# A change to a kernel

A Trainium2 kernel in raw Bass. Each change is traced through the code before it is run; then its result is given, and at the end why.

## The inputs

From the reference program:

~~~python
kernel_name = 'mk_gnn_resnorm_d2_gnn_r16_1a518b'
~~~

The reference program's inputs, by name, type and shape:

~~~text
x: float32 [6250, 128]
src: int32 [106250]
dst: int32 [106250]
edge_attr_32: float32 [106250, 32]
edge_type_2: int32 [106250]
edge_type_8: int32 [106250]
edge_weight: float32 [106250]
L0_gnn_Wq: float32 [128, 128]
L0_gnn_Wk: float32 [128, 128]
L0_gnn_Wv: float32 [128, 128]
L0_gnn_rel_q: float32 [2, 128]
L0_gnn_rel_k: float32 [2, 128]
L0_gnn_rel_v: float32 [2, 128]
L0_gnn_Wt: float32 [32, 128]
L0_gnn_bt: float32 [128]
L0_gnn_Wd1: float32 [2, 64]
L0_gnn_bd1: float32 [64]
L0_gnn_Wd2: float32 [64, 8]
L0_gnn_bd2: float32 [8]
L0_gnn_decay_scale: float32 [8]
L0_gnn_c_mag: float32 []
L0_gnn_hyp_beta: float32 [8]
L0_gnn_logit_alpha: float32 [8]
L0_gnn_Wo: float32 [128, 128]
L0_gnn_bo: float32 [128]
L0_gnn_g1: float32 [128]
L0_gnn_be1: float32 [128]
L0_gnn_g2: float32 [128]
L0_gnn_be2: float32 [128]
L0_gnn_Wf1: float32 [128, 512]
L0_gnn_bf1: float32 [512]
L0_gnn_Wf2: float32 [512, 128]
L0_gnn_bf2: float32 [128]
L1_gnn_task_embedding: float32 [128]
L1_gnn_W_src: float32 [128, 128]
L1_gnn_b_src: float32 [128]
L1_gnn_W_dst: float32 [128, 128]
L1_gnn_b_dst: float32 [128]
L1_gnn_edge_emb: float32 [8, 128]
L1_gnn_att: float32 [4, 32]
L1_gnn_W_out: float32 [128, 128]
L1_gnn_b_out: float32 [128]
L1_gnn_norm_w: float32 [128]
L1_gnn_norm_b: float32 [128]
L1_gnn_W_film: float32 [128, 256]
L1_gnn_b_film: float32 [256]
~~~

## The kernel

This version passes the check below. Parts that the changes do not touch are left out, as marked.

~~~python
import math
from contextlib import ExitStack
import numpy as np
import concourse.bass as bass
from concourse import mybir
F32 = mybir.dt.float32
BF16 = mybir.dt.bfloat16
I32 = mybir.dt.int32
ALU = mybir.AluOpType
ACT = mybir.ActivationFunctionType
AX = mybir.AxisListType
ET = mybir.EngineType
P = 128
D = 128
BN = 120
NT = P - BN
G = 16
QS = 4
GROUPS = 4
BIG = 1e30
H0, H1 = 8, 4
# ... lines 22 to 26 left out
RQ = 16
JB = 3
W0, W1 = D + H0, D + H1
R0 = 3 * D + H0
LQ0, RQ0, LAG0, NQN = 4, 12, 7, 2
GB = 4
# ... lines 33 to 35 left out
    def __init__(self, sem, per, credit=0):
        self.sem, self.per, self.credit = sem, per, credit
    def at(self, g, k):
        return g * self.per + (self.credit + k)
class Chain:
    def __init__(self, eng, sem, base=0):
        self.eng, self.sem, self.base, self.n = eng, sem, base, 0
    def did(self, ins):
        self.n += 1
        ins.then_inc(self.sem, 1)
    def settle(self, but=0):
        self.eng.wait_ge(self.sem, self.base + (self.n - but))
# ... lines 48 to 50 left out
def apart(eng, passed):
    eng.sem_inc(passed, 1)
# ... lines 53 to 85 left out
class Kept:
    def __init__(self, nc, ctx, io, sz):
        self.io, self.sz = io, sz
        S, nbp = sz.steps, sz.nbp
        def sb(name, shape, dt=F32):
            return ctx.enter_context(nc.sbuf_tensor(name, shape, dt))
        self.tile_block = sb("tile_block", [2, S], I32)
        self.iden = sb("iden", [P, P])
# ... lines 94 to 104 left out
        self.qm = self.big[:, 0:nbp * 256].rearrange("p (b c) -> p b c", c=256)
# ... lines 106 to 152 left out
def stage(nc, ctx, prefix, retired=None):
    def sb(name, shape, dt=F32):
        return ctx.enter_context(nc.sbuf_tensor(f"{prefix}_{name}", shape, dt))
    def pb(name, shape, dt=F32):
        return ctx.enter_context(nc.psum_tensor(f"{prefix}_{name}", shape, dt))
    def sem(name):
        s = ctx.enter_context(nc.semaphore(f"{prefix}_{name}"))
        if retired is not None:
            retired.append(s.num)
        return s
    return sb, pb, sem
# ... lines 164 to 178 left out
def prepare(nc, k, ctx):
    io, sz = k.io, k.sz
    T, S, NB = sz.tiles, sz.steps, sz.nb
    C = S // P if S % P == 0 else S // P + 1
    sb, pb, sem = stage(nc, ctx, "pre", k.retired)
# ... lines 184 to 190 left out
    count = cut([P, T])
# ... lines 192 to 215 left out
    loaded, ident, vec, vdone, pool, sched, late, act_s = (sem(n) for n in (
# ... lines 217 to 259 left out
    def on_gpsimd(pl, more):
        nc.gpsimd.memset(k.iden[:, :], 0.0).then_inc(ident, 1)
        nc.gpsimd.iota(io_i[:, :], pattern=[[1, P]], base=0, channel_multiplier=0).then_inc(pool, 1)
        nc.gpsimd.iota(stepno_i[:, :], pattern=[[P, C]], base=0, channel_multiplier=1).then_inc(pool, 1)
        nc.gpsimd.memset(k.wd1[:, :], 0.0).then_inc(ident, 1)
        pl.wait_ge(ident, 2)
        nc.gpsimd.affine_select(out=k.iden[:, :], in_=k.iden[:, :], compare_op=ALU.not_equal, fill=1.0,
                                base=0, pattern=[[-1, P]], channel_multiplier=1).then_inc(pool, 1)
        more(pl)
        pl.wait_ge(typed, 2)
        nc.gpsimd.partition_all_reduce(tall[:, :], tmax[:, :], P, bass.bass_isa.ReduceOp.max).then_inc(pool, 1)
# ... lines 271 to 273 left out
    def on_vector(dve):
        v = Chain(dve, vec)
        V = nc.vector
# ... lines 277 to 283 left out
        dve.sem_inc(typed, 1)
        v(V.tensor_reduce(tmax[:, :], typesf[:, :], AX.X, ALU.max))
        dve.sem_inc(typed, 1)
# ... lines 287 to 290 left out
        dve.sem_inc(denominator, 1)
# ... lines 292 to 320 left out
        dve.sem_inc(vdone, 1)
# ... lines 322 to 330 left out
        dve.sem_inc(type_rows, 1)
        dve.sem_inc(vdone, 1)
# ... lines 333 to 335 left out
def edge_rows(nc, k, ctx, both_i, bno, scheduled, banks):
    io, sz = k.io, k.sz
    S = sz.steps
    C = S // P
    NX = sz.joins
    sb, pb, sem = stage(nc, ctx, "er", k.retired)
# ... lines 342 to 362 left out
    count, begin, gap, dgap, zero, junk = (sb(m, [P, sz.etiles]) for m in ("count", "begin", "gap", "dgap", "zero", "junk"))
# ... lines 364 to 369 left out
    vec, edge_major, ent_out, rows_done, ends_in, sched2, out, sched2_out, turned, kept, numbered = (sem(m) for m in (
        "vec", "edge_major", "ent_out", "rows_done", "ends_in", "sched2", "out", "sched2_out", "turned", "kept", "numbered"))
    emptied = sem("emptied")
    def on_gpsimd(pl):
        pl.wait_ge(scheduled, 1)
        for c in range(C):
            nc.gpsimd.indirect_dma_start(
                meta[:, c, :], None, io["meta"],
                bass.IndirectOffsetOnAxis(ap=both_i[:, 0, c:c + 1], axis=0)).then_inc(k.meta_in, 16)
        nc.gpsimd.iota(no_i[:, :], pattern=[[0, 1]], base=0, channel_multiplier=1).then_inc(numbered, 1)
        pl.wait_ge(k.meta_in, 16 * C)
    def on_vector(dve):
        V = nc.vector
# ... lines 383 to 399 left out
        dve.sem_inc(rows_done, 1)
# ... lines 401 to 404 left out
        v.settle(but=2)
# ... lines 406 to 415 left out
        dve.sem_inc(kept, 1)
# ... lines 417 to 424 left out
        dve.sem_inc(rows_done, 1)
# ... lines 426 to 447 left out
        dve.sem_inc(sched2, 1)
# ... lines 449 to 455 left out
    def on_tensor(pe):
# ... lines 457 to 464 left out
    def on_sync(sp):
# ... lines 466 to 491 left out
        sp.sem_inc(emptied, 1)
    return dict(sync=on_sync, gpsimd=on_gpsimd, vector=on_vector, tensor=on_tensor, emptied=emptied, edge_major=edge_major)
def tables0(nc, k, ctx):
    io, sz = k.io, k.sz
    NBP, T = sz.nbp, sz.tiles
# ... lines 497 to 500 left out
    XT, FT = 6, 4
    sb, pb, sem = stage(nc, ctx, "tab", k.retired)
    qm = k.qm
# ... lines 504 to 519 left out
    decay = [cut([P, P]) for u in range(FT)]
# ... lines 521 to 528 left out
    vec, toact, fract, prepared, spread_w = (sem(m) for m in ("vec", "toact", "fract", "prepared", "spread_w"))
# ... lines 530 to 538 left out
    def early(sp):
        for a in range(2):
            sp.dma_start(wd2[a * HID:(a + 1) * HID, :], io["L0_gnn_Wd2"]).then_inc(mlp_in, 16)
        for to, w in ((bdv, "bd2"), (dsv, "decay_scale")):
            sp.dma_start(to[:, :], io["L0_gnn_" + w].partition_broadcast(TG), allow_slow_non_contiguous=True).then_inc(mlp_in, 16)
# ... lines 544 to 551 left out
    def on_sync(sp):
        sp.dma_start(qm[BN:P, :, :], bc(k.d_typerows, 1, NBP)).then_inc(type_rows_in, 16)
# ... lines 554 to 582 left out
    def on_gpsimd(pl):
        pl.wait_ge(toact, 1)
        for c in range(C):
# ... lines 586 to 591 left out
            nc.gpsimd.indirect_dma_start(
                by_step[c % 2], None, k.d_tile_decay[0:last * TG, :],
                bass.IndirectOffsetOnAxis(ap=k.step_tile[:, c:c + 1], axis=0)).then_inc(k.decays_in[c % 2], 16)
    def first_vector(dve):
        V = nc.vector
# ... lines 597 to 605 left out
        dve.sem_inc(spread_w, 1)
        return v
    def norms(dve, v):
        V = nc.vector
# ... lines 610 to 618 left out
        dve.sem_inc(toact, 1)
# ... lines 620 to 624 left out
        dve.sem_inc(toact, 1)
# ... lines 626 to 634 left out
        dve.sem_inc(scaled_w, 1)
    def scales(dve, v):
        V = nc.vector
# ... lines 638 to 652 left out
    def rows(dve, emptied):
        V = nc.vector
# ... lines 655 to 666 left out
    def on_scalar(act, typet_out, emptied):
        A = nc.scalar
# ... lines 669 to 700 left out
        for j in range(NGR):
# ... lines 702 to 705 left out
            for b in blocks(j):
# ... lines 707 to 709 left out
                A.copy(qm[0:BN, b, 0:D], pq[b % 2][0:BN, 0:D]).then_inc(q_kept, 1)
# ... lines 711 to 719 left out
            A.activation(decay[j % FT], th[j % 2][:, :], ACT.Exp, scale=dsv[:, :]).then_inc(done, 1)
# ... lines 721 to 730 left out
    def on_tensor(pe, edges, edge_major):
        M = nc.tensor.matmul
# ... lines 733 to 743 left out
        for j in range(NGR):
# ... lines 745 to 763 left out
            for t in range(8):
                p, q = t // QS, t % QS
                last = M(p_d[j % 2][:, 0:P], w2[:, t, :], hid[j % 2][p][:, q * P:(q + 1) * P], start=(t == 0), stop=(t == 7))
            last.then_inc(raw, 1)
    return dict(early=early, weights=weights, sync=on_sync, first_gpsimd=first_gpsimd, gpsimd=on_gpsimd, first_vector=first_vector, norms=norms, scales=scales,
                rows=rows, scalar=on_scalar, tensor=on_tensor, banks=[*pq, *pkv])
def front(nc, k):
    with ExitStack() as ctx:
# ... lines 772 to 775 left out
        with nc.Block() as block:
# ... lines 777 to 791 left out
            def _(dve):
# ... lines 793 to 797 left out
                tab["rows"](dve, er["emptied"])
# ... lines 799 to 805 left out
def load_steps(nc, k, eng, which, s0, quads):
# ... lines 807 to 809 left out
    _, vals = nc.values_load_multi_w_load_instructions(
        k.tile_block[which:which + 1, bass.ds(s0, n)], engines=(eng,), min_val=0,
        max_val=(k.sz.nb if which else k.sz.tiles) - 1, skip_runtime_bounds_check_because="clamped where it is worked out")
    return vals
def nth0(i, c, per=1, plus=0):
    v = c * per + plus
    return v if i is None else i * (RQ0 * per) + v
def edges0(nc, k):
    io, sz = k.io, k.sz
    NBP, S, T = sz.nbp, sz.steps, sz.tiles
    W = W0
    NQUAD = S // QS
    GS = LQ0 * QS
    BQ = 1
    with ExitStack() as ctx:
        sb, pb, sem = stage(nc, ctx, "e0", k.retired)
        qm, acc = k.qm, k.acc0
        rows = Carve(k.pair)([P, RQ0 * QS, R0])
        node = [sb(f"node{u}", [P, NQN * QS * P], BF16) for u in range(3)]
        gate = [sb(f"gate{u}", [P, P + 1]) for u in range(3)]
        decay = [sb(f"decay{u}", [P, P]) for u in range(3)]
        feat = [sb(f"feat{u}", [P, P]) for u in range(6)]
        idx = [sb(f"idx{u}", [P, GS], I32) for u in range(3)]
        oht = [sb(f"oht{u}", [P, QS * P]) for u in range(3)]
        oh = [sb(f"oh{u}", [P, QS, R_LAST + 1]) for u in range(2)]
        bound = [sb(f"bound{u}", [P, BQ * QS, W]) for u in range(3)]
        lg = [sb(f"lg{u}", [P, H0, GS]) for u in range(3)]
        d2 = [sb(f"d2{u}", [P, GS]) for u in range(3)]
        dist = sb("dist", [P, GS])
        far = sb("far", [P, H0, GS])
        scaled_l = sb("scaled_l", [P, P])
        fwd = sb("fwd", [P, P])
        top = [sb(f"top{u}", [P, P]) for u in range(2)]
        below = sb("below", [P, P])
# ... lines 844 to 861 stand in the diff
        vec = sem("vec")
        def live(i, c):
            return i is not None or 0 <= c < sz.quads
        def group(i, c, per=1, plus=0):
            v = c // LQ0 * per + plus
            return v if i is None else i * (RQ0 // LQ0 * per) + v
        def slot(i, c, ring, per):
            v = per * (c // ring + 1)
# ... lines 870 to 873 left out
        with nc.Block() as block:
            @block.sync
            def _(sp):
                tiles = {}
                def load_group(i, c):
# ... lines 879 to 882 left out
                    sp.dma_start(gate[u][:, :], k.d_gate[bass.ds(g * GS, GS), :].unsqueeze(0).broadcast_to([H0, GS, P + 1]))\
                        .then_inc(group_in[u], 16)
                    sp.dma_start(decay[u][:, :], k.d_decay[bass.ds(g * GS, GS), :].rearrange("t (h e) -> h t e", h=H0))\
                        .then_inc(group_in[u], 16)
                def load_node(i, c):
                    u = c // NQN % 3
                    if i is not None or c >= 3 * NQN:
                        sp.wait_ge(oht_built, nth0(i, c - 2 * NQN))
                    g = c // NQN if i is None else i * (RQ0 // NQN) + c // NQN
                    for d, a, b in ((k.d_node, 0, BN), (k.d_type2, BN, P)):
                        rows_of = d.rearrange("(g s) e -> g (s e)", s=NQN * QS)[bass.ds(g, 1), :]
                        sp.dma_start(node[u][a:b, :], rows_of.broadcast_to([b - a, NQN * QS * P])).then_inc(node_in[u], 16)
                def load_feat(i, c):
                    if c % 4 == 1 or c == 0:
                        tiles["of"] = load_steps(nc, k, ET.SP, 0, nth0(i, c, QS), 4 if c else 1)
                    if i is not None or c >= 6:
                        sp.wait_ge(times, nth0(i, c - 5))
                    for t in range(2):
                        j = (c - 1) % 4 * QS + t if c else t
                        sp.dma_start(feat[c % 6][t * TE_ROWS:(t + 1) * TE_ROWS, :],
                                     io["edge_attr"][bass.ds(tiles["of"][j], 1), :, :].rearrange("a r e -> (a r) e"))\
# ... lines 904 to 915 left out
                for d, w in ((k.d_bound0, W0), (k.d_bound1, W1)):
                    for c0, c1 in ((0, P - 24), (P - 24, w)):
                        sp.dma_start(d[sz.quads * QS:S, :, c0:c1].rearrange("s k w -> (s k) w"),
                                     k.iden[0:2 * (S - sz.quads * QS), 24:24 + c1 - c0]).then_inc(zeroed, 16)
# ... lines 920 to 925 left out
                chunks = sz.quads // BQ
# ... lines 927 to 929 left out
            def _(pl):
                def gather(i, c):
                    if c % LQ0 == 0:
                        pl.wait_ge(idx_in, group(i, c, 1, 1))
                    if i is not None or c >= RQ0:
                        pl.wait_ge(sums, nth0(i, c - RQ0 + 1, 2))
                    apart(pl, k.passed)
                    for t in range(QS):
                        nc.gpsimd.indirect_dma_start(
                            rows[:, c % RQ0 * QS + t, 0:3 * D], None, k.d_table0,
                            bass.IndirectOffsetOnAxis(ap=idx[c // LQ0 % 3][:, c % LQ0 * QS + t:c % LQ0 * QS + t + 1], axis=0))\
                            .then_inc(rows_in[c % RQ0], 16)
                for c in range(sz.quads):
                    gather(None, c)
            @block.vector
            def _(dve):
                V = nc.vector
# ... lines 947 to 953 stand in the diff
                        dve.wait_ge(node_in[u], slot(i, c, 3 * NQN, 32))
                    if i is not None or c >= 3:
                        dve.wait_ge(points, nth0(i, c - 2))
                    q = c % NQN * QS * P
                    V.tensor_scalar(oht[c % 3][:, :], node[u][:, q:q + QS * P], k.part[:, :], None, ALU.is_equal)\
                        .then_inc(oht_built, 1)
                def emit(i, c):
                    w, a = c - LAG0, c - LAG0 - 2
                    v = Chain(dve, vec, count["base"])
                    r = c % RQ0 * QS
                    key = rows[:, r:r + QS, 0:D]
                    if live(i, a) and (a % 4 == 3 or a == 0):
                        count["blocks"] = load_steps(nc, k, ET.DVE, 1, nth0(i, a, QS), 4 if a % 4 == 3 else 3)
                    def add(t):
                        if not live(i, a):
                            return
# ... lines 970 to 978 stand in the diff
                    maxing = c % LQ0 == 1 and live(i, m1)
# ... lines 980 to 995 stand in the diff
                    if live(i, c + 2):
                        transposed_onehot(i, c + 2)
                    add(2)
                    if live(i, w):
                        if i is not None or w >= 2:
                            dve.wait_ge(sums, nth0(i, w - 1, 2))
                        V.tensor_tensor(oh[w % 2][:, :, :], bc(k.iota[:, 0:R_LAST + 1], 1, QS),
                                        bc(k.code[:, bass.ds(nth0(i, w, QS), QS)], 2, R_LAST + 1), ALU.is_equal)
                    if leveling:
                        u = m // LQ0 % 3
                        dve.wait_ge(rooted, group(i, m, 1, 1))
                        v.did(V.tensor_tensor(far[:, :, :], bc(k.heads[:, 1, :], 2, GS), bc(dist[:, :], 1, H0), ALU.mult))
                    if maxing:
# ... lines 1009 to 1015 stand in the diff
                        r = w % RQ0 * QS
                        val = rows[:, r:r + QS, 2 * D:3 * D].rearrange("p t (h d) -> p t h d", h=H0)
                        V.tensor_tensor(val, val, bc(rows[:, r:r + QS, 3 * D:R0], 3, D // H0), ALU.mult).then_inc(scaled, 1)
                    if leveling:
                        v.settle()
                        v.did(V.tensor_tensor(lg[u][:, :, :], lg[u][:, :, :], far[:, :, :], ALU.add))
                        v.settle()
                        dve.sem_inc(leveled, 1)
                    if maxing:
                        v.settle()
                        v.did(V.tensor_tensor_scan(fwd[:, :], gate[u][:, 0:P], scaled_l[:, :], -3 * BIG, ALU.add, ALU.max))
                    add(3)
                    if maxing:
                        v.settle()
                        mine = top[m1 // LQ0 % 2]
                        if i is not None or m1 >= 2 * LQ0:
                            dve.wait_ge(kept, group(i, m1, 1, -1))
                        v(V.tensor_tensor_scan(mine[:, ::-1], gate[u][:, 1:P + 1][:, ::-1], fwd[:, ::-1], -3 * BIG,
                                               ALU.add, ALU.max))
# ... lines 1035 to 1042 stand in the diff
                    transposed_onehot(None, c)
                for j in range(k.sz.joins):
                    if j % 16 == 0:
                        tiles = load_joins(nc, k, ET.DVE, 0, j, k.sz.etiles)
                    V.tensor_scalar(k.apart[:, j:j + 1], k.joinf[:, j:j + 1], k.entry[:, bass.ds(tiles[j % 16], 1)], None, ALU.subtract)
                whole(emit)
            @block.scalar
            def _(act):
                A = nc.scalar
                def index(i, c):
# ... lines 1053 to 1055 left out
                    A.copy(idx[c // LQ0 % 3][:, :], k.index0[:, bass.ds(nth0(i, c, QS), GS)]).then_inc(idx_in, 1)
                tiles = {}
                def load_feat(i, c):
                    if c % 4 == 1 or c == 0:
                        tiles["of"] = load_steps(nc, k, ET.Activation, 0, nth0(i, c, QS), 4 if c else 1)
                    if i is not None or c >= 6:
                        act.wait_ge(times, nth0(i, c - 5))
                    for t in range(2, QS):
                        j = (c - 1) % 4 * QS + t if c else t
                        act.dma_start(feat[c % 6][t * TE_ROWS:(t + 1) * TE_ROWS, :],
                                      io["edge_attr"][bass.ds(tiles["of"][j], 1), :, :].rearrange("a r e -> (a r) e"))\
                            .then_inc(feat_in[c % 6], 16)
                def emit(i, c):
                    w, m1 = c - LAG0 - 1, c - 3 - LQ0
                    if c % LQ0 == 1 and live(i, c - 1 + 2 * LQ0):
                        index(i, c - 1 + 2 * LQ0)
# ... lines 1072 to 1078 stand in the diff
                            if h == 0 and w % BQ == 0 and (i is not None or w >= 3 * BQ):
                                act.wait_ge(added, nth0(i, w - 2 * BQ))
                                n = w // BQ // 3
                                act.wait_ge(bound_out[w // BQ % 3], 16 * n if i is None else i * (RQ0 // BQ // 3 * 16) + 16 * n)
                            t = w % BQ * QS + 2 * h
                            A.copy(bound[w // BQ % 3][0:R_LAST + 1, t:t + 2, :], p_r[h][0:R_LAST + 1, :, 0:W]).then_inc(evicted, 1)
                    if live(i, w):
                        act.wait_ge(evicted, nth0(i, w + 1, 2))
                        act.dma_start(k.d_bound0[bass.ds(nth0(i, w, QS), QS), :, :].rearrange("s k w -> k s w"),
                                      bound[w % 3][R_FIRST:R_LAST + 1, :, :]).then_inc(bound_out[w % 3], 16)
# ... lines 1089 to 1095 stand in the diff
                        load_feat(i, c + 5)
                    if c % LQ0 == LQ0 - 1 and live(i, c - LQ0 + 1):
                        act.wait_ge(squared, nth0(i, c + 1) if live(i, c) else sz.quads)
                        if i is not None or c >= LQ0:
                            act.wait_ge(leveled, group(i, c))
                        A.activation(dist[:, :], d2[c // LQ0 % 3][:, :], ACT.Sqrt).then_inc(rooted, 1)
                    if c % LQ0 == 1 and live(i, c - 1 - LQ0):
                        g = c - 1 - LQ0
                        act.wait_ge(maxed, group(i, g, 1, 1))
                        if i is not None or g >= LQ0:
                            act.wait_ge(back, group(i, g))
                        A.activation(ext[:, :], below[:, :], ACT.Exp).then_inc(exps, 1)
                        A.copy(k.tops[:, bass.ds(group(i, g), 1), :], top[g // LQ0 % 2][:, 0:P:P - 1].unsqueeze(1)).then_inc(kept, 1)
# ... lines 1109 to 1114 left out
            def _(pe):
                M = nc.tensor.matmul
                held = {}
                pe.wait_ge(weights_in, 16 * QS)
                def edge(i, c):
                    if c % 4 == 1 or c == 0:
                        held["blocks"] = load_steps(nc, k, ET.PE, 1, nth0(i, c, QS), 4 if c else 1)
                    of = [held["blocks"][(c - 1) % 4 * QS + t if c else t] for t in range(QS)]
# ... lines 1123 to 1143 stand in the diff
                    if live(i, w):
                        pe.wait_ge(scaled, nth0(i, w + 1))
                        for h in range(2):
                            if i is not None or w >= 1:
                                pe.wait_ge(evicted, nth0(i, w, 2, h - 1))
                            for t in range(2 * h, 2 * h + 2):
                                last = M(p_r[h][0:R_LAST + 1, t - 2 * h, 0:W], oh[w % 2][:, t, :],
                                         rows[:, w % RQ0 * QS + t, 2 * D:R0], start=True, stop=True)
                            last.then_inc(sums, 1)
                    if live(i, c + 1):
                        edge(i, c + 1)
# ... lines 1155 to 1168 stand in the diff
    def __init__(self, nc, k, ctx):
        self.io, self.k = k.io, k
        NBP = k.sz.nbp
        sb, pb, sem = stage(nc, ctx, "w0")
        self.cols = sb("cols", [P, 8])
        self.wo = sb("wo", [P, D])
        self.wf1 = sb("wf1", [P, FF])
        self.wf2 = sb("wf2", [P, FF // P, D])
# ... lines 1177 to 1183 left out
        self.count = 0
    def load(self, sp):
        io = self.io
        def bring(dst, src):
            sp.dma_start(dst, src, allow_slow_non_contiguous=True).then_inc(self.loaded, 16)
            self.count += 16
# ... lines 1190 to 1202 left out
def nodes0(nc, k, w):
# ... lines 1204 to 1208 left out
    with ExitStack() as ctx:
        sb, pb, sem = stage(nc, ctx, "n0", k.retired)
# ... lines 1211 to 1221 left out
        rd = sb("rd", [BN, NBP, H0])
# ... lines 1223 to 1233 left out
        p_a, p_y1, p_y2, p_y3, p_v, p_o = (pb(m, [P, 512]) for m in ("p_a", "p_y1", "p_y2", "p_y3", "p_v", "p_o"))
        p_f = [pb(f"p_f{u}", [P, 512]) for u in range(2)]
        folded, bias_summed, biased, vec = sem("folded"), sem("bias_summed"), sem("biased"), sem("vec")
# ... lines 1237 to 1255 left out
        with nc.Block() as block:
            @block.sync
            def _(sp):
# ... lines 1259 to 1262 left out
                for t, (b, n) in enumerate(groups):
                    u = t % 2
                    rows = slice(b * BN, (b + n) * BN)
                    sp.wait_ge(x1_made, done(t, "block"))
                    sp.dma_start(k.d_x1[rows, :].rearrange("(b p) d -> p b d", p=BN), x1[u][:, 0:n, :]).then_inc(x1_out[u], 16)
                    sp.wait_ge(rows_made, done(t, "block"))
                    sp.dma_start(k.d_table1[rows, :].rearrange("(b p) d -> p b d", p=BN), srow[u][:, 0:n, :]).then_inc(rows_out[u], 16)
# ... lines 1270 to 1274 left out
            def _(dve):
                V = nc.vector
                v = Chain(dve, vec)
                def norm(t):
# ... lines 1279 to 1281 left out
                    V.tensor_tensor(ag[t % 2][:, 0:n, :].rearrange("p b (h d) -> p b h d", h=H0),
                                    num[:, b:b + n, :].rearrange("p b (h d) -> p b h d", h=H0),
                                    bc(rd[:, b:b + n, :], 3, D // H0), ALU.mult).then_inc(normed, 1)
# ... lines 1285 to 1287 left out
                dve.wait_ge(w.loaded, w.count)
# ... lines 1289 to 1303 left out
                dve.sem_inc(biased, 1)
# ... lines 1305 to 1315 left out
                dve.sem_inc(folded, 1)
# ... lines 1317 to 1320 left out
                dve.sem_inc(biased, 1)
                def scale(t, r, root, p_y, col, to, made):
# ... lines 1323 to 1325 left out
                    V.scalar_tensor_tensor(to[:, 0:m], p_y[:, 0:m], col, r[:, 0:m], ALU.add, ALU.mult).then_inc(made, 1)
                def leave(t):
# ... lines 1328 to 1334 left out
                    for j in range(n):
# ... lines 1336 to 1341 left out
                        dve.sem_inc(rows_made, 1)
# ... lines 1343 to 1352 left out
            def _(act):
                A = nc.scalar
                for it in range(NGR + 3):
                    if at(it):
# ... lines 1357 to 1359 left out
                        A.copy(agt[:, 0:cols(it)], p_a[:, 0:cols(it)]).then_inc(lifted, 1)
# ... lines 1361 to 1376 left out
                    if at(it):
# ... lines 1378 to 1381 left out
                        A.activation(sq1[:, 0:m], p_y1[:, 0:m], ACT.Square, bias=BO).then_inc(squared1, 1)
# ... lines 1383 to 1397 left out
                    if at(it - 1):
                        t = it - 1
                        act.wait_ge(summed2, t + 1)
                        A.activation(sq2[:, 0:cols(t)], p_y2[:, 0:cols(t)], ACT.Square, bias=BF).then_inc(squared2, 1)
                    if at(it - 2):
# ... lines 1403 to 1406 left out
                        A.activation(sq3[:, 0:m], p_y3[:, 0:m], ACT.Square, bias=BE).then_inc(squared3, 1)
# ... lines 1408 to 1414 left out
            def _(pe):
                M = nc.tensor.matmul
# ... lines 1417 to 1426 left out
                for it in range(NGR + 3):
# ... lines 1428 to 1441 left out
                    if at(it - 1):
# ... lines 1443 to 1445 left out
                        for c in range(NC):
                            if t * NC + c >= 2:
                                pe.wait_ge(gelled, t * NC + c - 1)
                            M(p_f[c % 2][:, 0:m], wf1g[:, c * P:(c + 1) * P], h[t % 2][:, 0:m], start=True, stop=True).then_inc(fed, 1)
                    if at(it):
# ... lines 1451 to 1456 left out
                        M(p_y1[:, 0:m], woc[:, :], agt[:, 0:m], start=False, stop=True).then_inc(summed1, 1)
# ... lines 1458 to 1470 left out
                    if at(it):
# ... lines 1472 to 1477 left out
                        M(p_v[:, 0:m], mean[:, :], sq1[:, 0:m], start=True, stop=True).then_inc(var1, 1)
# ... lines 1479 to 1488 left out
                    if at(it - 2):
# ... lines 1490 to 1497 left out
                        M(p_y3[:, 0:m], cg2[:, :], n2[:, 0:m], start=False, stop=True).then_inc(summed3, 1)
                    if at(it - 1):
# ... lines 1500 to 1506 left out
                        M(p_v[:, 0:m], mean[:, :], sq2[:, 0:m], start=True, stop=True).then_inc(var2, 1)
# ... lines 1508 to 1510 left out
def edges1(nc, k):
    io, sz = k.io, k.sz
    NBP, S = sz.nbp, sz.steps
    W = W1
    NQUAD = S // QS
    with ExitStack() as ctx:
        sb, pb, sem = stage(nc, ctx, "e1", k.retired)
# ... lines 1518 to 1520 left out
        rows = cut([P, RQ * QS, W])
        bound = [cut([P, 4 * QS, W]) for u in range(2)]
# ... lines 1523 to 1526 left out
        oht = [sb(f"oht{u}", [P, QS * P]) for u in range(4)]
        oh = [sb(f"oh{u}", [P, QS, R_LAST + 1]) for u in range(2)]
        prod = sb("prod", [P, QS, D])
        lg = [sb(f"lg{u}", [P, H1, LQ * QS]) for u in range(2)]
# ... lines 1531 to 1533 left out
        ext = sb("ext", [P, P])
        p_x = [pb(f"p_x{u}", [P, QS, 256]) for u in range(2)]
        p_r = [pb(f"p_r{u}", [P, 2, 256]) for u in range(2)]
        p_l = pb("p_l", [P, 512])[:, 0:P]
        p_e = pb("p_e", [P, 512])[:, 0:P]
# ... lines 1539 to 1543 left out
        oht_built, x_summed, x_read, scaled = sem("oht_built"), sem("x_summed"), sem("x_read"), sem("scaled")
        turned, maxed, exps, back, spread = sem("turned"), sem("maxed"), sem("exps"), sem("back"), sem("spread")
        sums, evicted, added = sem("sums"), sem("evicted"), sem("added")
        kept, bound_out = sem("kept"), [sem(f"bound_out{u}") for u in range(2)]
        vec = sem("vec")
# ... lines 1549 to 1552 left out
        def live(i, c):
            return i is not None or 0 <= c < sz.quads
        with nc.Block() as block:
            @block.sync
            def _(sp):
                sp.dma_start(index1[:, :], k.d_index1).then_inc(index_in, 16)
                sp.dma_start(att[:, :], io["L1_gnn_att"].rearrange("h d -> (h d)").partition_broadcast(P)).then_inc(att_in, 16)
                def group_in(i, c):
                    u = c // LQ % 2
                    g = c // LQ if i is None else i * 2 + c // LQ
                    if i is not None or c >= 2 * LQ:
                        sp.wait_ge(oht_built, nth(i, c - LQ))
# ... lines 1565 to 1597 left out
            def _(dve):
# ... lines 1599 to 1605 left out
                def transposed_onehot(i, c):
# ... lines 1607 to 1612 left out
                    V.tensor_scalar(oht[c % 4][:, :], node[u][:, q:q + QS * P], k.part[:, :], None, ALU.is_equal).then_inc(oht_built, 1)
                counted = {}
                def emit(i, c):
# ... lines 1616 to 1634 left out
                    if live(i, w):
                        if w % LQ == 0:
                            dve.wait_ge(spread, w // LQ + 1 if i is None else i * 2 + (w // LQ + 1))
                        r = slice(w % RQ * QS, w % RQ * QS + QS)
                        val = rows[:, r, 0:D].rearrange("p t (h d) -> p t h d", h=H1)
                        V.tensor_tensor(val, val, bc(rows[:, r, D:W], 3, D // H1), ALU.mult).then_inc(scaled, 1)
                    if live(i, c):
                        v.settle()
                        V.tensor_tensor(mine.rearrange("p h t -> p t h"), mine.rearrange("p h t -> p t h"),
                                        p_x[c % 2][:, :, D:W], ALU.add).then_inc(x_read, 1)
                    def add(t):
# ... lines 1646 to 1649 left out
                        to = acc[t % 2][:, bass.ds(counted["blocks"][(a - 1) % 4 * QS + t if a else t], 1), :]
# ... lines 1651 to 1672 left out
                    if maxing:
                        if i is not None or m >= LQ:
                            dve.wait_ge(exps, m // LQ if i is None else i * 2 + m // LQ)
                        V.tensor_tensor(below[:, :], p_l[:, :], top[u][:, :], ALU.subtract).then_inc(maxed, 1)
                    if live(i, a):
                        v.settle()
                        dve.sem_inc(added, 1)
# ... lines 1680 to 1685 left out
            def _(act):
                A = nc.scalar
                def index(i, c):
# ... lines 1689 to 1692 left out
                    A.copy(idx[u][:, :], index1[:, bass.ds(nth(i, c, QS), LQ * QS)]).then_inc(idx_in, 1)
                def emit(i, c):
# ... lines 1695 to 1697 left out
                    if c % LQ == 1 and live(i, c - 1 - LQ):
                        m = c - 1 - LQ
                        act.wait_ge(back, m // LQ + 1 if i is None else i * 2 + (m // LQ + 1))
                        r0 = m % RQ * QS
                        A.copy(rows[:, r0:r0 + LQ * QS, D:W], p_e[:, :].rearrange("p (h t) -> p t h", h=H1)).then_inc(spread, 1)
                    if live(i, w):
                        for h in range(2):
                            act.wait_ge(sums, nth(i, w, 2, h + 1))
                            if h == 0 and w % 4 == 0 and (i is not None or w >= 8):
                                act.wait_ge(added, nth(i, w - 4))
# ... lines 1708 to 1710 left out
                            A.copy(bound[w // 4 % 2][0:R_LAST + 1, t:t + 2, :], p_r[h][0:R_LAST + 1, :, 0:W]).then_inc(evicted, 1)
                        if w % 4 == 3 or not live(i, w + 1):
                            n = w % 4 + 1
                            act.wait_ge(evicted, nth(i, w + 1, 2))
                            act.dma_start(k.d_bound1[bass.ds(nth(i, w - n + 1, QS), n * QS), :, :].rearrange("s k w -> k s w"),
                                          bound[w // 4 % 2][R_FIRST:R_LAST + 1, 0:n * QS, :]).then_inc(bound_out[w // 4 % 2], 16)
                    if c % LQ == 0 and live(i, m):
                        act.wait_ge(maxed, m // LQ + 1 if i is None else i * 2 + (m // LQ + 1))
                        if i is not None or m >= LQ:
                            act.wait_ge(back, m // LQ if i is None else i * 2 + m // LQ)
                        A.activation(ext[:, :], below[:, :], ACT.Exp).then_inc(exps, 1)
                        A.copy(k.tops[:, bass.ds(m // LQ if i is None else i * 2 + m // LQ, 1), :],
                               top[m // LQ % 2][:, 0:P:P - 1].unsqueeze(1)).then_inc(kept, 1)
# ... lines 1724 to 1727 left out
            def _(pe):
                M = nc.tensor.matmul
                held = {}
                def edge(i, c):
                    if c % 4 == 1 or c == 0:
                        held["blocks"] = load_steps(nc, k, ET.PE, 1, nth(i, c, QS), 4 if c else 1)
                    pe.wait_ge(oht_built, nth(i, c + 1))
# ... lines 1735 to 1745 left out
                def emit(i, c):
# ... lines 1747 to 1753 left out
                    if c % LQ == 1 and live(i, c - 1 - LQ):
                        m = c - 1 - LQ
                        pe.wait_ge(exps, m // LQ + 1 if i is None else i * 2 + (m // LQ + 1))
                        if i is not None or m >= LQ:
                            pe.wait_ge(spread, m // LQ if i is None else i * 2 + m // LQ)
                        nc.tensor.transpose(p_e[:, :], ext[:, :], k.iden[:, :]).then_inc(back, 1)
# ... lines 1760 to 1776 left out
def join_tiles(nc, k, H, W, LS, d_bound, acc, tag, bring=None):
    sz = k.sz
    S, TE, NJ = sz.steps, sz.etiles, sz.joins
    L = 2 * S
    NG = S // LS
    PB = LS // 4
    with ExitStack() as ctx:
        sb, pb, sem = stage(nc, ctx, f"jt{tag}", k.retired)
# ... lines 1785 to 1796 left out
        ids_in, parts_in, vec, lined, below, exps, turned, shared, built, sums = (sem(m) for m in (
# ... lines 1798 to 1803 left out
        with nc.Block() as block:
            @block.sync
            def _(sp):
                for a, to in ((0, ids), (1, pen)):
                    sp.dma_start(to[:, :], k.d_ent[a].rearrange("s k -> (s k)").partition_broadcast(H)).then_inc(ids_in, 16)
# ... lines 1809 to 1817 left out
            def _(dve):
# ... lines 1819 to 1824 left out
                for b in range(4):
                    dve.wait_ge(lined, b + 1)
                    line = p_line[:, b, 0:PB * 2 * NG].rearrange("h (t g k) -> h t g k", g=NG, k=2)
                    of = slice(b * PB, (b + 1) * PB)
# ... lines 1829 to 1840 left out
                for j in range(NJ):
# ... lines 1842 to 1845 left out
                    to = acc[j % len(acc)][:, bass.ds(blocks[j % 16], 1), :]
# ... lines 1847 to 1856 left out
            def _(pe):
# ... lines 1858 to 1867 left out
                for j in range(NJ):
                    if j % 16 == 0:
                        tiles = load_joins(nc, k, ET.PE, 0, j, TE)
                    if j % JB == 0:
                        pe.wait_ge(built, j + JB)
                        if j >= 3 * JB:
                            pe.wait_ge(vec, adds["from"] + (j - 2 * JB))
# ... lines 1875 to 1878 left out
class Weights1:
    def __init__(self, nc, k, ctx):
        self.io, self.k = k.io, k
        NBP = k.sz.nbp
        sb, pb, sem = stage(nc, ctx, "w1")
# ... lines 1884 to 1892 left out
        self.count = 0
# ... lines 1894 to 1906 left out
def nodes1(nc, k, w):
    io, sz = k.io, k.sz
    NBP = sz.nbp
    W = D + H1
# ... lines 1911 to 1915 left out
    with ExitStack() as ctx:
        sb, pb, sem = stage(nc, ctx, "n1", k.retired)
# ... lines 1918 to 1932 left out
        p_t = [pb(f"p_t{u}", [P, 512]) for u in range(2)]
        p_m = [pb(f"p_m{u}", [P, GB, D]) for u in range(2)]
        p_g = pb("p_g", [P, 512])
        tb, film_mm, toact, th, folded, vec = (sem(m) for m in ("tb", "film_mm", "toact", "th", "folded", "vec"))
        normed, turned, lifted, summed = sem("normed"), sem("turned"), sem("lifted"), sem("summed")
        biased, residual = sem("biased"), sem("residual")
        y_made, squared, root_a, z_made, var_made, root_b, shifts = (
            sem(m) for m in ("y_made", "squared", "root_a", "z_made", "var_made", "root_b", "shifts"))
# ... lines 1941 to 2160 left out
~~~

## The check

Each version is built for the chip and then run in the instruction-level simulator with its race detector on. The run must end, and the outputs must be finite and agree with the reference within bounds. A version can fail by a data race, a semaphore race, a deadlock, NaN or inf, wrong values, a read of memory that it has not written, or a refusal by the build. The simulator fills memory that was never written with NaN and refuses most reads of bytes that still belong to an earlier tile.

## Change 1, to the kernel above

~~~diff
--- before.py
+++ after.py
@@ -844,18 +844,17 @@
         ext = sb("ext", [P, P])
         wbd = sb("wbd", [P, QS, D])
         p_t = pb("p_t", [P, QS, D])
-        p_q = pb("p_q", [P, QS, D])
-        p_m = [pb(f"p_m{u}", [P, QS, D]) for u in range(2)]
+        p_x = [pb(f"p_x{u}", [P, QS, 2 * D]) for u in range(2)]
         p_r = [pb(f"p_r{u}", [P, 2, 256]) for u in range(2)]
-        p_l = pb("p_l", [P, 512])
-        p_e = pb("p_e", [P, 512])
+        p_le = pb("p_le", [P, 512])
+        p_l, p_e = p_le[:, 0:P], p_le[:, 2 * P:3 * P]
         weights_in, ready, idx_in = sem("weights_in"), sem("ready"), sem("idx_in")
         node_in, group_in, bound_out = ([sem(f"{m}{u}") for u in range(3)] for m in ("node_in", "group_in", "bound_out"))
         kept, zeroed = sem("kept"), sem("zeroed")
         feat_in = [sem(f"feat_in{u}") for u in range(6)]
         rows_in = k.gathered0
-        oht_built, times, queries, points = sem("oht_built"), sem("times"), sem("queries"), sem("points")
-        multiplied, squared = sem("multiplied"), sem("squared")
+        oht_built, times, points = sem("oht_built"), sem("times"), sem("points")
+        keyed, multiplied, squared = sem("keyed"), sem("multiplied"), sem("squared")
         rooted, leveled, turned, maxed, exps = sem("rooted"), sem("leveled"), sem("turned"), sem("maxed"), sem("exps")
         back, spread, scaled, sums, evicted, added = (sem(m) for m in (
             "back", "spread", "scaled", "sums", "evicted", "added"))
@@ -947,7 +946,7 @@
                 v = Chain(dve, vec)
                 V.memset(wbd[:, :, :], 0.0).then_inc(ready, 1)
                 v.did(V.memset(acc, 0.0))
-                count = {"base": v.n}
+                count = {"base": v.n, "added": v.n}
                 def transposed_onehot(i, c):
                     u = c // NQN % 3
                     if c % NQN == 0:
@@ -970,9 +969,9 @@
                         if t == 0:
                             dve.wait_ge(evicted, nth0(i, a + 1, 2))
                         to = acc[:, bass.ds(count["blocks"][((a - 3) % 4 if a >= 3 else a) * QS + t], 1), :]
-                        v.settle(but=1 if live(i, c) and t < 3 else 0)
-                        last = V.tensor_tensor(to, to, bound[a // BQ % 3][0:BN, a % BQ * QS + t, :].unsqueeze(1), ALU.add)
-                        v.did(last)
+                        dve.wait_ge(vec, count["added"])
+                        v.did(V.tensor_tensor(to, to, bound[a // BQ % 3][0:BN, a % BQ * QS + t, :].unsqueeze(1), ALU.add))
+                        count["added"] = v.base + v.n
                     m = c - LQ0
                     leveling = c % LQ0 == 0 and live(i, m)
                     m1 = c - 1 - LQ0
@@ -980,16 +979,15 @@
                     if live(i, c):
                         dve.wait_ge(rows_in[c % RQ0], slot(i, c, RQ0, 16 * QS))
                         dve.wait_ge(times, nth0(i, c + 1))
-                        v.did(V.tensor_tensor(key, key, p_t[:, :, :], ALU.add))
+                        V.tensor_tensor(key, key, p_t[:, :, :], ALU.add).then_inc(keyed, 1)
                     add(0)
                     if live(i, c):
-                        v.settle(but=1 if live(i, a) else 0)
-                        dve.wait_ge(queries, nth0(i, c + 1))
-                        v.did(V.tensor_tensor(key, key, p_q[:, :, :], ALU.mult))
+                        dve.wait_ge(keyed, nth0(i, c + 1))
+                        dve.wait_ge(points, nth0(i, c + 1))
+                        V.tensor_tensor(key, key, p_x[c % 2][:, :, 0:D], ALU.mult).then_inc(multiplied, 1)
                     add(1)
                     if live(i, c):
-                        v.settle(but=1 if live(i, a) else 0)
-                        dve.sem_inc(multiplied, 1)
+                        dve.wait_ge(multiplied, nth0(i, c + 1))
                         mine = lg[c // LQ0 % 3][:, :, c % LQ0 * QS:c % LQ0 * QS + QS]
                         v.did(V.tensor_reduce(mine.rearrange("p h t -> p t h"),
                                               key.rearrange("p t (h d) -> p t h d", h=H0), AX.X, ALU.add))
@@ -1009,7 +1007,7 @@
                         u = m1 // LQ0 % 3
                         dve.wait_ge(turned, group(i, m1, 1, 1))
                         dve.wait_ge(group_in[u], slot(i, m1, RQ0, 16 * 2))
-                        v.did(V.tensor_tensor(scaled_l[:, :], p_l[:, 0:P], decay[u][:, :], ALU.mult))
+                        v.did(V.tensor_tensor(scaled_l[:, :], p_l, decay[u][:, :], ALU.mult))
                     if live(i, w):
                         if w % LQ0 == 0:
                             dve.wait_ge(spread, group(i, w, 1, 1))
@@ -1035,8 +1033,8 @@
                         if i is not None or m1 >= LQ0:
                             dve.wait_ge(exps, group(i, m1))
                         V.tensor_tensor(below[:, :], scaled_l[:, :], mine[:, :], ALU.subtract).then_inc(maxed, 1)
-                    v.settle()
                     if live(i, a):
+                        dve.wait_ge(vec, count["added"])
                         dve.sem_inc(added, 1)
                     count["base"] += v.n
                 for c in range(2):
@@ -1072,7 +1070,7 @@
                     if c % LQ0 == 3 and live(i, m1):
                         act.wait_ge(back, group(i, m1, 1, 1))
                         r = m1 % RQ0 * QS
-                        A.copy(rows[:, r:r + GS, 3 * D:R0], p_e[:, 0:P].rearrange("p (h t) -> p t h", h=H0)).then_inc(spread, 1)
+                        A.copy(rows[:, r:r + GS, 3 * D:R0], p_e.rearrange("p (h t) -> p t h", h=H0)).then_inc(spread, 1)
                     if live(i, w):
                         for h in range(2):
                             act.wait_ge(sums, nth0(i, w, 2, h + 1))
@@ -1089,7 +1087,7 @@
                     if live(i, c):
                         act.wait_ge(points, nth0(i, c + 1))
                         for t in range(QS):
-                            last = A.activation(p_m[c % 2][:, t, :], p_m[c % 2][:, t, :], ACT.Square,
+                            last = A.activation(p_x[c % 2][:, t, D:2 * D], p_x[c % 2][:, t, D:2 * D], ACT.Square,
                                                 accum_out=d2[c // LQ0 % 3][:, c % LQ0 * QS + t:c % LQ0 * QS + t + 1])
                         last.then_inc(squared, 1)
                     if live(i, c + 5):
@@ -1123,21 +1121,20 @@
                     r = c % RQ0 * QS
                     pe.wait_ge(feat_in[c % 6], slot(i, c, 6, 16 * QS))
                     if i is not None or c >= 1:
-                        pe.wait_ge(multiplied, nth0(i, c))
+                        pe.wait_ge(keyed, nth0(i, c))
                     M(p_t[:, :, :].rearrange("p t d -> p (t d)"), feat[c % 6][:, :], wbd[:, :, :].rearrange("p t d -> p (t d)"),
                       start=True, stop=True).then_inc(times, 1)
                     pe.wait_ge(oht_built, nth0(i, c + 1))
-                    for t in range(QS):
-                        last = M(p_q[:, t, :], oht[c % 3][:, t * P:(t + 1) * P], qm[:, bass.ds(of[t], 1), 0:D], start=True, stop=True)
-                    last.then_inc(queries, 1)
                     pe.wait_ge(rows_in[c % RQ0], slot(i, c, RQ0, 16 * QS))
                     if i is not None or c >= 2:
                         pe.wait_ge(squared, nth0(i, c - 1))
-                    m = p_m[c % 2]
-                    M(m[:, :, :], k.iden[:, :], rows[:, r:r + QS, D:2 * D], start=True, stop=False)
-                    for t in range(QS):
-                        last = M(m[:, t, :], oht[c % 3][:, t * P:(t + 1) * P], qm[:, bass.ds(of[t], 1), D:2 * D],
-                                 start=False, stop=(t == QS - 1))
+                        pe.wait_ge(multiplied, nth0(i, c - 1))
+                    x = p_x[c % 2]
+                    for h in range(2):
+                        M(x[:, 2 * h:2 * h + 2, D:2 * D], k.iden[:, :], rows[:, r + 2 * h:r + 2 * h + 2, D:2 * D], start=True, stop=True)
+                        for t in range(2 * h, 2 * h + 2):
+                            last = M(x[:, t, :], oht[c % 3][:, t * P:(t + 1) * P], qm[:, bass.ds(of[t], 1), :],
+                                     start=False, stop=True, skip_group_check=True)
                     last.then_inc(points, 1)
                 def emit(i, c):
                     w = c - LAG0 - 1
@@ -1155,14 +1152,14 @@
                     if c % LQ0 == 0 and live(i, c - LQ0):
                         g = c - LQ0
                         pe.wait_ge(leveled, group(i, g, 1, 1))
-                        nc.tensor.transpose(p_l[:, 0:P], lg[g // LQ0 % 3][:, :, :].rearrange("p h t -> p (h t)"), k.iden[:, :])\
+                        nc.tensor.transpose(p_l, lg[g // LQ0 % 3][:, :, :].rearrange("p h t -> p (h t)"), k.iden[:, :])\
                             .then_inc(turned, 1)
                     if c % LQ0 == 2 and live(i, c - 2 - LQ0):
                         g = c - 2 - LQ0
                         pe.wait_ge(exps, group(i, g, 1, 1))
                         if i is not None or g >= LQ0:
                             pe.wait_ge(spread, group(i, g))
-                        nc.tensor.transpose(p_e[:, 0:P], ext[:, :], k.iden[:, :]).then_inc(back, 1)
+                        nc.tensor.transpose(p_e, ext[:, :], k.iden[:, :]).then_inc(back, 1)
                 edge(None, 0)
                 whole(emit)
 class Weights0:
~~~

### Trace

**Step 1. The hunks, in order.**
- H1: `p_q` (1 bank) and `p_m[0..1]` become `p_x[0..1]`, `[P, 4, 256]` fp32. `p_l` and `p_e` become columns 0:128 and 256:384 of one tile `p_le`. `queries` goes, `keyed` is new.
- H2: `count["added"]` is new.
- H3: `add(t)` waits on `vec >= count["added"]` in place of `settle(but=…)`.
- H4: the key add increments `keyed`; the multiply waits on `keyed` and `points`, reads `p_x[c % 2][:, :, 0:D]` and increments `multiplied`; the reduce waits on `multiplied`.
- H5: `scaled_l` reads `p_l`.
- H6: the closing `v.settle()` goes; `added` follows a wait on `count["added"]`.
- H7: ScalarE copies from `p_e`.
- H8: Square works in place on `p_x[c % 2][:, t, D:2 * D]`.
- H9: the `p_t` matmul waits on `keyed`; new matmuls fill `p_x`, guarded by `squared` and `multiplied`.
- H10: the transposes write `p_l` and `p_e`.

**Step 2. PSUM space.** `p_t` 2048 B, `p_x` 2 × 4096 B, `p_r` 2 × 2048 B, `p_le` 2048 B: 16384 B, exactly 8 banks. It fits.

**Step 3. The matmuls into `p_x`.** Each t takes 1024 B, so t = 0, 1 lie in the first bank of the tile and t = 2, 3 in the second. For h = 0 the identity matmul writes fp32 columns 128:256 and 384:512 with `start=True`. The Trainium skill, "PSUM — Partial Sum Buffer", states that such a matmul clears the written-bits of the whole bank on the quadrants it writes, then sets those of its own columns. The following `start=False` matmul on `x[:, 0, :]` overwrites columns 0:128 (bits clear) and adds on 128:256 (bits set). t = 1 behaves alike; h = 1 repeats this in the second bank. No output crosses a bank. `qm` has 256 columns per block, matching the output width. The values equal the old `p_q` and `p_m`. What `skip_group_check` covers in the builder, the Trainium skill does not say.

**Step 4. TensorE against the readers of `p_x`.** With `i = None`, `nth0` returns `c * per + plus`. `edge(2)` rewrites `p_x[0]` after `squared >= 1` and `multiplied >= 1`, the two readers of quad 0. `edge(9)` waits for 8 on both, quad 7 being the last user of `p_x[1]`. The last quad follows the same rule. Both readers wait for `points >= c + 1`, raised by the last matmul. These waits close the question.

**Step 5. The two readers against each other.** Is VectorE's multiply ordered against ScalarE's Square within quad c?
- VectorE: `dve.wait_ge(keyed, c + 1)`, `dve.wait_ge(points, c + 1)`, then it reads `p_x[c % 2][:, :, 0:D]`: columns 0:128 and 256:384 of both banks, 128 partitions.
- ScalarE: `act.wait_ge(points, c + 1)`, then four activations read and write `p_x[c % 2][:, t, D:2 * D]`: columns 128:256 and 384:512 of the same two banks, 128 partitions.

For c = 0: ScalarE's earlier blocks in `emit` (`w = -8`, `m1 = -7`) are not live, so `points >= 1` releases Square. VectorE's waits before the multiply are `rows_in`, `times`, `keyed` and `points`; `add(0)` returns since `a = -9`. None of them is `squared`. ScalarE's wait on `times` comes from TensorE, and it never waits on `multiplied` before Square. Both engines start on the same increment. The same holds for c = 9 and the last quad: `evicted >= 2(a + 1)` covers copies from an older ScalarE `emit` only. The Trainium skill, "PSUM — Partial Sum Buffer", states that two engines on one bank and quadrant collide even on disjoint columns, ScalarE against VectorE included. Before the change `p_q` and `p_m` were separate banks. This is an unordered bank conflict from quad 0 on.

**Step 6. `p_t` under `keyed`.** `edge(c)` rewrites `p_t` after `keyed >= c`, raised by the add of quad c − 1, the only printed reader of `p_t`. `edge(1)` needs 1. The order holds.

**Step 7. The shared bank `p_le`.** For group G the four accesses are: TensorE writes `p_l` (after `leveled >= G + 1`), VectorE reads it (after `turned >= G + 1`), TensorE writes `p_e` (after `exps >= G + 1`), ScalarE reads it (after `back >= G + 1`).
- The `p_l` read precedes the `p_e` write through `v.settle()`, `maxed` and `exps`.
- The `p_e` read of group G against the `p_l` write of group G + 1: for G = 0 ScalarE copies at c = 7 (`m1 = 0`), TensorE transposes `p_l` at c = 8 after `leveled >= 2`. `leveled` 2 follows `rooted >= 2`, raised by the Sqrt later in ScalarE's `emit(7)`. VectorE also has `wait_ge(spread, group(w, 1, 1))` at `w = 0`, which is c = 7: `spread >= 1`, passed before `sem_inc(leveled)` at c = 8. In general `w = 4G` falls at c = 4G + 7, one trip before. That wait closes it.

**Step 8. The `vec` counts.** After the `acc` memset, base and added are 1. The chain count now leaves out the key add and the multiply. A trip with a live `a` and a live `c` runs `add(0)` (base + 1), `add(1)` (base + 2), the reduce (base + 3), `add(2)` (base + 4); each add waits for the count that the previous add reaches, so read-after-write on `acc` is held. The closing wait covers `add(3)` before `added`. `Chain.__call__` is left out; `count["base"] += v.n` is unchanged.

**Step 9. The removed `v.settle()`.** It covered the reduce into `lg` and the `top` scan. The reduce is issued before `add(2)`, so when `a` is live its count is below what `add(3)` waits for. For c < 9 `a` is not live: at c = 4 `leveling` calls `v.settle()` with the new base plus n, which includes the reduces of c = 0..3 before `lg[0]` is added to. Within this loop the key rows are, after the reduce, next overwritten by gathers behind `sums`. The increments on `vec` now stay unwaited across early trips, all from one engine, and every wait still names an exact count. Nothing fails here.

**Step 10. Deadlock.** TensorE's `edge(c + 1)` needs `keyed >= c + 1` and `multiplied >= c`; VectorE raises both from `times >= c + 1` and `points >= c`, given by `edge(c)` and `edge(c − 1)`. `oht_built >= c + 2` comes from `emit(c − 1)` on VectorE. No cycle forms.

**Step 11. Weighing.** Space, accumulation, `p_t`, `p_le` and the counts close. The pair in Step 5 has no ordering on any schedule and first arises at quad 0: ScalarE writes and VectorE reads the same banks of `p_x[0]`, released by one increment of `points`. The bytes are disjoint, so the finding depends on the conflict being judged by bank. The forecast is a data race in the form of a PSUM bank conflict.

Verdict before the run: it fails with a data race (chance of passing: 27 in 100).

### Result

The version failed with a data race.

~~~text
PsumBankConflict: PSUM bank conflict (core 0): DVE READ(e0_p_x0) and the earlier Activation WRITE(e0_p_x0) both use PSUM bank 1, partitions 0-31, and nothing orders them: the earlier instruction is Activation instruction #546 and engine DVE is only synchronized with Activation instructions through #533.
Prior Instruction I-26922 : ACT Activation out=[dt.float32@e0_p_x0_set+384:[[1024, 128], [1, 128]], dt.float32@e0_d20_set+1:[[16, 128], [1, 1]]] in=[dt.float32@e0_p_x0_set+384:[[1024, 128], [1, 128]], 0, 1, 0] func=ActivationFunctionType.Square 
Current Instruction I-11505 : DVE TensorTensor wait:S[e0_points]>=1 out=[dt.float32@pair_set:[[18816, 128], [392, 4], [1, 128]]] in=[dt.float32@pair_set:[[18816, 128], [392, 4], [1, 128]], dt.float32@e0_p_x0_set:[[1024, 128], [256, 4], [1, 128]]] op=AluOpType.mult  update:S[e0_multiplied]++1
~~~

## Trying a fix

Step 5 found this: `DVE READ(e0_p_x0)` is quad 0's multiply, waiting for `points` 1, and `Activation WRITE(e0_p_x0)` is Square at offset 384, t = 1, both in bank 1. A repair must order the two readers; a wait for `multiplied` before Square does it.

~~~diff
--- before.py
+++ after.py
@@ -1087,4 +1087,5 @@
                     if live(i, c):
                         act.wait_ge(points, nth0(i, c + 1))
+                        act.wait_ge(multiplied, nth0(i, c + 1))
                         for t in range(QS):
                             last = A.activation(p_x[c % 2][:, t, D:2 * D], p_x[c % 2][:, t, D:2 * D], ACT.Square,
~~~

Square of quad c now starts after the multiply of quad c, for both banks of `p_x`. Before that multiply VectorE needs only `evicted` from ScalarE's trip c - 1, and TensorE's `edge(c)` needs `squared` up to c - 1, so no cycle forms. The next `multiplied` increment follows VectorE's own wait, so the count is exact. The remaining risk is a later fault hidden by this stop at quad 0, in the `vec` counts or `p_le`. Chance of passing: 86 in 100.

The patched version passed the check.

The run confirms that ordering ScalarE's Square behind VectorE's multiply removes the conflict; the patched version was not run on a chip. The patch cures the fault and gives up the overlap of those two readers within a quad. The forecast's "needs only `evicted` from ScalarE's trip c - 1" is false: for c = 8, VectorE's trip 7 also waits for `spread`, which ScalarE's trip 7 raises before its Square. No cycle follows. "A repair must order the two readers" is also too strong: putting their columns in separate banks, as in the original kernel, would remove this conflict too.

## Why change 1 failed

The deciding rule is in the Trainium skill, "PSUM — Partial Sum Buffer": two engines on one bank and quadrant at once collide even on disjoint columns, with an error status and mostly wrong reads (a write that met only a read landed intact). A chip would be harmed whenever the two overlap (not run). In the original kernel both engines were also unordered, but `p_q` and `p_m` were separate banks.

The trace in hindsight. Step 5 decided it, and it holds: the pair and the quad are those of the message. The message settles Step 11's doubt: the conflict is judged by bank although the bytes are disjoint. Step 3's open point on `skip_group_check` is settled for the build and the simulator, since the patched version keeps those matmuls. It also keeps `p_le` and the `vec` counts, and its run met no fault in what Steps 7 to 9 trace. Step 8 rested on the left-out `Chain.__call__`, and Step 5 on the order inside the left-out `whole`.

To carry over. When a change merges two PSUM tiles so that their columns share a bank, list every engine that touches each bank and check that accesses by different engines to one bank and quadrant are ordered, reads against reads included; the producer increment that releases two consumers does not by itself order them against each other.
